# Six-layer decoder with entropy gate, self and cross attention, and feed-forward

A Trainium2 kernel in raw Bass, and a series of changes to it. Each change is traced through the code, then its result is given.

The kernel records instructions for five queues (`pe`, `act`, `dve`, `pool`, `sp`) through `q.put`, which returns a token of semaphore name and count; a later `put` waits for the tokens in its `after` list. Buffers come from rings such as `slot`, `ptslot`, `lnslot`, `csslot` and `bank`, whose `take()` also returns the tokens stored by the last `free`. A prologue computes the gates and the first cross attention, then six layers each run 64 self-attention units, fold the cross weights, and run sixteen cross-attention tiles through `scores`, `normal`, `turn` and `output`. Layer norms and feed-forward run as generator chains that `back.tick()` advances one `yield` at a time between the main steps. Activations stay in `t`, with normalised, split copies in `tn_hi` and `tn_lo`, and a last block writes the output.

## The inputs

The reference program's inputs, by name, type and shape:

~~~text
x: float32 [8, 256, 128]
ctx_512: float32 [8, 64, 64]
mask_BxSxS_ik0: int32 [8, 256, 256]
mask_Bx1xS2_if1: int32 [8, 1, 64]
L0_xattn_Wq: float32 [128, 128]
L0_xattn_Wk: float32 [128, 64]
L0_xattn_Wv: float32 [128, 64]
L0_xattn_Wo: float32 [128, 128]
L0_xattn_gate_w1: float32 [64, 192]
L0_xattn_gate_b1: float32 [64]
L0_xattn_gate_w2: float32 [1, 64]
L0_xattn_gate_b2: float32 [1]
L0_xattn_ent_w: float32 [1, 128]
L0_xattn_ent_b: float32 [1]
L0_xattn_ln_scale: float32 [128]
L0_xattn_ln_bias: float32 [128]
L0_xattn_mem_pos_embed: float32 [1, 64, 128]
L1_xattn_Wq: float32 [128, 128]
L1_xattn_bq: float32 [128]
L1_xattn_Wk: float32 [64, 128]
L1_xattn_bk: float32 [128]
L1_xattn_Wv: float32 [64, 128]
L1_xattn_bv: float32 [128]
L1_xattn_Wo: float32 [128, 128]
L1_xattn_bo: float32 [128]
L2_xattn_norm_g: float32 [128]
L2_xattn_norm_b: float32 [128]
L2_xattn_sa_kv: float32 [6, 128, 2048]
L2_xattn_sa_q: float32 [6, 128, 1024]
L2_xattn_sa_ow: float32 [6, 1024, 128]
L2_xattn_sa_ob: float32 [6, 128]
L2_xattn_ca_kv: float32 [6, 64, 2048]
L2_xattn_ca_q: float32 [6, 128, 1024]
L2_xattn_ca_ow: float32 [6, 1024, 128]
L2_xattn_ca_ob: float32 [6, 128]
L2_xattn_ff_w1: float32 [6, 128, 512]
L2_xattn_ff_b1: float32 [6, 512]
L2_xattn_ff_w2: float32 [6, 512, 128]
L2_xattn_ff_b2: float32 [6, 128]
L2_xattn_pre_g: float32 [6, 128]
L2_xattn_pre_b: float32 [6, 128]
L3_xattn_Wq: float32 [128, 128]
L3_xattn_bq: float32 [128]
L3_xattn_Wk: float32 [64, 128]
L3_xattn_bk: float32 [128]
L3_xattn_Wv: float32 [64, 128]
L3_xattn_bv: float32 [128]
L3_xattn_gamma: float32 [128]
L3_xattn_beta: float32 [128]
~~~

## The kernel

This version passes the check below. Parts that the changes do not touch are left out, as marked.

~~~python
from contextlib import ExitStack
import numpy as np
import concourse.bass as bass
from concourse import mybir
F32 = mybir.dt.float32
F32R = mybir.dt.float32r
BF16 = mybir.dt.bfloat16
I32 = mybir.dt.int32
ALU = mybir.AluOpType
ACT = mybir.ActivationFunctionType
AX = mybir.AxisListType
NB, SEQ, DM = 8, 256, 128
NCTX, DC = 64, 64
TOK = NB * SEQ
NT = TOK // 128
NLAYER, NH, HD, FF = 6, 16, 64, 512
NHP = NH // 2
CK = NB * NCTX
H0 = 16
NG, GT = 4, 4
GTOK = GT * 128
NEG = -float(2 ** 33)
BIG = 3.0e38
COLS = ["gate_b1", "gate_b2", "ent_b", "l1_bq", "l1_bk", "l1_bv", "l3_bq", "l3_bk", "norm_g", "norm_b"]
COL = {n: i for i, n in enumerate(COLS)}
PRE_G, PRE_B, FFB = len(COLS), len(COLS) + NLAYER, len(COLS) + 2 * NLAYER
NCOL = FFB + NLAYER * 4
ROWS = ["ln_scale", "ln_bias", "l1_bo"]
ROWS3 = ["l3_bv", "l3_gamma", "l3_beta"]
ROW = {n: i for r in (ROWS, ROWS3) for i, n in enumerate(r)}
SMALL = [("wq0", 128, 128), ("wk0T", 64, 128), ("wv0", 128, 64), ("wo0T", 128, 128), ("pos0T", 128, 64),
# ... lines 32 to 40 left out
class Queues:
# ... lines 42 to 45 left out
    def put(self, engine, call, after=(), signal=True, by=1, sem=None):
        waits = []
        for s, v in flat(after):
            if v > self.waited[engine].get(s, 0):
                self.waited[engine][s] = v
                waits = [w for w in waits if w[0] != s] + [(s, v)]
        sem = sem or engine
        if signal:
            self.count[sem] = self.count.get(sem, 0) + by
        self.work[engine].append((waits, call, sem if signal else None, by))
        return (sem, self.count.get(sem, 0))
    def run(self, engine, handle, sems):
# ... lines 58 to 63 left out
def flat(after):
    if isinstance(after, tuple) and len(after) == 2 and isinstance(after[0], str):
        return [after]
    out = []
    for a in after:
        out += flat(a)
    return out
# ... lines 71 to 74 left out
    def take(self):
        if all(self.held):
            raise ValueError("every buffer is held")
        while self.held[self.at]:
            self.at = (self.at + 1) % len(self.views)
        i = self.at
        self.held[i] = True
        self.at = (i + 1) % len(self.views)
        return i, self.views[i], self.freed[i]
    def free(self, i, after):
        self.freed[i], self.held[i] = flat(after), False
class Background:
    def __init__(self):
        self.chains = []
    def start(self, chain):
        self.chains.append(chain)
    def tick(self, times=1):
        for _ in range(times):
            for chain in list(self.chains):
                try:
                    next(chain)
                except StopIteration:
                    self.chains.remove(chain)
    def drain(self):
        while self.chains:
            self.tick()
def decoder_kernel(nc, A, out):
    q = Queues(["pe", "act", "dve", "pool", "sp"])
    ctx = ExitStack()
    with ctx:
        def sb(name, shape, dt=F32):
            return ctx.enter_context(nc.sbuf_tensor(name, shape, dt))
        def mm(o, l, r, start=True, stop=True, after=(), signal=False):
            return q.put("pe", lambda e: e.matmul(o, l, r, start=start, stop=stop), after, signal)
# ... lines 109 to 112 left out
        def tr(o, i, after=(), signal=False):
            return q.put("pe", lambda e: e.transpose(o, i, ident[:, :]), after, signal)
        def act(o, i, f=ACT.Copy, bias=0.0, scale=1.0, accum=None, after=()):
            if f == ACT.Copy:
                return q.put("act", lambda e: e.copy(o, i), after)
            if accum is None:
                return q.put("act", lambda e: e.activation(o, i, f, bias=bias, scale=scale), after)
            return q.put("act", lambda e: e.activation(o, i, f, bias=bias, scale=scale, accum_out=accum), after)
        def copy(eng, o, i, after=()):
            if eng == "act":
                return act(o, i, after=after)
            return q.put(eng, lambda e: e.tensor_copy(o, i), after)
        def tt(eng, o, a, b, op, after=()):
            return q.put(eng, lambda e: e.tensor_tensor(o, a, b, op), after)
        def ts(eng, o, a, s1, s2, op0, op1=None, after=()):
            if op1 is None:
                return q.put(eng, lambda e: e.tensor_scalar(o, a, s1, None, op0), after)
            return q.put(eng, lambda e: e.tensor_scalar(o, a, s1, s2, op0, op1), after)
        def stt(o, a, s, b, op0, op1, after=()):
            return q.put("dve", lambda e: e.scalar_tensor_tensor(out=o, in0=a, scalar=s, in1=b, op0=op0, op1=op1), after)
        def red(o, i, op, after=()):
            return q.put("dve", lambda e: e.tensor_reduce(o, i, AX.X, op), after)
        def recip(o, i, after=()):
            return q.put("dve", lambda e: e.reciprocal(o, i), after)
        def fill(eng, o, v, after=()):
            return q.put(eng, lambda e: e.memset(o, v), after)
        def load(o, i, group, after=()):
            return q.put("sp", lambda e: e.dma_start(o, i), after, by=16, sem="ld_" + group)
        def tables(after=()):
            q.put("act", lambda e: e.preload_act_table_set("natural_log_exp_and_others"), after, signal=False)
# ... lines 143 to 182 left out
        psums = [ctx.enter_context(nc.psum_tensor(f"ps{i}", [128, 512], F32)) for i in range(8)]
# ... lines 184 to 194 left out
        S = {}
        back = Background()
        def f(ap):
            return ap.bitcast(F32)
        def col(name):
            return cols[:, COL[name]:COL[name] + 1]
# ... lines 201 to 211 left out
        def small(name, o=so):
            at, r, n = o[name]
            return stage[0:r, at:at + n]
# ... lines 215 to 250 left out
        for a in range(NB // 2):
            v1_read = mm(ps[:, DM * a:DM * a + DM], v1[:, 128 * a:128 * a + 128], small("wo1"), after=[freed, kv1_ready],
                         signal=(a == NB // 2 - 1))
        vw_ready = copy("act", vw, ps[:, :].rearrange("p (a d) -> p a d", a=NB // 2), after=[v1_read])
        bank.free(i, vw_ready)
        for g in range(NG):
            s = slice(GTOK * g, GTOK * g + GTOK)
            tn_ready[g] = split_sb(xT[:, s], tn_hi[:, s], tn_lo[:, s], loaded_xT)
# ... lines 259 to 262 left out
            z2 = copy("dve", entw[:, b, b:b + 1], small("entw"), after=[entw_zero, loaded])
        i, ps, freed = bank.take()
        for b in range(NB):
            last = mm(ps[0:NB, 0:SEQ], entw[:, b, :], xT[:, SEQ * b:SEQ * b + SEQ], b == 0, b == NB - 1,
                      after=[freed, z2, loaded_xT], signal=(b == NB - 1))
        e_bank = i
        def entropy_gate(buf):
            e_l, e_p, e_g = buf[0:NB, 128:384], buf[0:NB, 384:640], buf[0:NB, 640:896]
            e_s, e_1 = buf[0:NB, 64:96], buf[0:NB, 896:1024]
            o8 = fill("pool", e_1, 1.0)
            k = ts("dve", e_l, psums[e_bank][0:NB, 0:SEQ], cols[0:NB, COL["ent_b"]:COL["ent_b"] + 1], None, ALU.add,
                   after=[last, loaded_cols])
            bank.free(e_bank, k)
            k = red(e_s[:, 0:1], e_l, ALU.max, after=[k])
            k = ts("dve", e_l, e_l, e_s[:, 0:1], None, ALU.subtract, after=[k])
            k = act(e_p, e_l, ACT.Exp, accum=e_s[:, 1:2], after=[k])
            yield
            k = recip(e_s[:, 2:3], e_s[:, 1:2], after=[k])
            k = ts("dve", e_p, e_p, e_s[:, 2:3], None, ALU.mult, after=[k])
            k = ts("dve", e_l, e_p, 1e-9, None, ALU.add, after=[k])
            k = act(e_g, e_l, ACT.Ln, after=[k])
            yield
            k = tt("dve", e_g, e_g, e_p, ALU.mult, after=[k])
            k = red(e_s[:, 3:4], e_g, ALU.add, after=[k])
            k = ts("dve", e_s[:, 4:5], e_s[:, 3:4], -1.0, None, ALU.is_lt, after=[k])
            k = ts("dve", e_s[:, 8:16], ident[0:NB, 0:NB], e_s[:, 4:5], None, ALU.mult, after=[k, loaded_id])
            yield
            i, ps, freed = bank.take()
            k = mm(ps[:, 0:NB], e_1, e_s[:, 8:16], after=[freed, k, o8], signal=True)
            k = copy("dve", rmask[:, :], ps[:, 0:NB], after=[k])
            bank.free(i, k)
            S["rmask"] = ts("dve", rinv[:, :], rmask[:, :], -1.0, 1.0, ALU.mult, ALU.add, after=[k])
        def masked_heads(j, buf, src, heads):
            for c, h in enumerate(heads):
                k = ts("pool" if c % 4 == 3 else "dve", buf[:, 128 * c:128 * c + 128], small(src), hmask[:, h:h + 1],
                       None, ALU.mult, after=[slot.freed[j], loaded])
                S["mh", c] = k
            return [S["mh", c] for c in range(len(heads))]
        def store_stack(ps, dst, m, after):
            a = act(dst, ps[:, :], after=[m, after])
            return tt("dve", dst[64:128, :], ps[64:128, :], f(dst[64:128, :]), ALU.subtract, after=[a])
        C_hi = big_hi[:, :].rearrange("p (b h k) -> p b h k", b=NB, h=NH)
        C_lo = big_lo[:, :].rearrange("p (b h k) -> p b h k", b=NB, h=NH)
        Vp = vals[:, :].rearrange("p (b h d) -> p b h d", b=NB, h=NHP)
        j0, buf0, _ = slot.take()
        back.start(entropy_gate(buf0))
        back.tick()
        c_ready = []
        for half in range(2):
            j, WM, _ = slot.take()
            wm = masked_heads(j, WM, "wq0", range(8 * half, 8 * half + 8))
            for c in range(8):
# ... lines 315 to 318 left out
                bank.free(i, k)
                c_ready = [k]
            slot.free(j, m)
            back.tick()
        kT0_read = m
        h_ready = []
# ... lines 325 to 369 left out
        for g in range(NG):
# ... lines 371 to 373 left out
            for b in range(2):
                za = ts("dve", zs[0:64, at + SEQ * b:at + SEQ * b + SEQ], ps[0:64, SEQ * b:SEQ * b + SEQ],
                        gbias[:, 2 * g + b:2 * g + b + 1], None, ALU.add,
                        after=[m, k, jfreed, gate_reads[g - 2] if g >= 2 else []])
            bank.free(i, za)
            z2, s2 = zs[0:64, at:at + GTOK], sg[0:64, at:at + GTOK]
            a = act(s2, z2, ACT.Sigmoid, after=[za, jfreed2])
            h = tt("dve", z2, z2, s2, ALU.mult, after=[a])
            for n in range(GT):
                last_g = mm(gps[:, GT * g + n:GT * g + n + 1], z2[:, 128 * n:128 * n + 128], small("g2"),
                            after=[h, gfreed], signal=(n == GT - 1))
            gate_reads.append(last_g)
        gate_ready = act(gate[:, :], gps[:, 0:NT], ACT.Sigmoid, bias=col("gate_b2"), after=[last_g])
        tables()
        bank.free(gi, gate_ready)
        slot.free(j, last_g)
        slot.free(j2, h)
        back.drain()
        slot.free(j0, [za, S["rmask"]])
        xT_read = [last_g, last, flat(tn_ready), kT0_read, v1_read]
        m01 = ts("dve", lnbuf[:, 1, :], mi, 0.0, None, ALU.not_equal, after=[loaded_m2])
        mrow = ts("dve", maskrow[0:1, :], mi[0:1, :], 0.0, NEG, ALU.is_equal, ALU.mult, after=[loaded_m2, mrow_zero])
        cm = tt("dve", lnbuf[:, 0, :], ctxT, lnbuf[:, 1, :], ALU.mult, after=[m01, mrow, loaded])
        m_parts = split_sb(lnbuf[:, 0, :], mHH[:, :], mLL[:, :], cm)
        lnslot.free(0, m_parts)
        lnslot.free(1, cm)
        def self_mask():
            mask_v = A["mask"].rearrange("(n p) k -> p n k", p=128)
            for n in range(0, NT, 2):
                i, buf, freed = lnslot.take()
                raw = buf.bitcast(I32).rearrange("p (n k) -> p n k", n=2)
                ld = load(raw, mask_v[:, n:n + 2, :], f"mask{i}", after=freed)
                yield
                k = ts("dve", maskb[:, n:n + 2, :], raw, 0.0, NEG, ALU.is_equal, ALU.mult, after=[ld])
                lnslot.free(i, k)
                k = red(rowscale[:, n:n + 2], maskb[:, n:n + 2, :], ALU.max, after=[k])
                S["mask"] = ts("dve", rowscale[:, n:n + 2], rowscale[:, n:n + 2], 0.0, -0.125, ALU.is_equal, ALU.mult,
                               after=[k])
        def values_through(H, after, free_of):
# ... lines 413 to 434 left out
        def cross_tiles(scale, c_ready, v_ready, masked, finish, chain):
            state = {}
            def scores(n):
                b = n // 2
                cs = slice(128 * n, 128 * n + 128)
                j, P, pfreed = slot.take()
                x, _, xfreed = csslot.take()
                subs = []
                for half in range(2):
                    i, ps, freed = bank.take()
                    hs = slice(8 * half, 8 * half + 8)
                    m = mm3(ps[:, :], (tn_hi[:, cs], tn_lo[:, cs]), (C_hi[:, b, hs, :], C_lo[:, b, hs, :]),
                            after=[freed, c_ready, tn_ready[n // GT]], signal=not masked, more=masked)
                    if masked:
                        mr = maskrow[:, NCTX * b:NCTX * b + NCTX].unsqueeze(1).to_broadcast([128, 8, NCTX])
                        m = mm(ps[:, :], ones[:, :], mr, False, True, after=[mrow, ones_set], signal=True)
                    v = ps[:, :].rearrange("p (h k) -> p h k", h=8)
                    k = red(cmx[:, x, hs], v, ALU.max, after=[m, xfreed])
                    k = tt("dve", P[:, 512 * half:512 * half + 512].rearrange("p (h k) -> p h k", h=8), v,
                           cmx[:, x, hs].unsqueeze(2).to_broadcast([128, 8, NCTX]), ALU.subtract, after=[k, pfreed])
                    bank.free(i, k)
                    subs.append(k)
                tn_free[n // GT] = [m]
                S["c_used"] = m
                state[n] = [j, P, x, act(P, P, ACT.Exp, scale=scale, after=[subs])]
            def normal(n):
                j, P, x, a = state[n]
                P3 = P.rearrange("p (h k) -> p h k", h=NH)
                k = red(csum[:, x, :], P3, ALU.add, after=[a])
                k = recip(crec[:, x, :], csum[:, x, :], after=[k])
                k = tt("pool", P3, P3, crec[:, x, :].unsqueeze(2).to_broadcast([128, NH, NCTX]), ALU.mult, after=[k])
                csslot.free(x, k)
                state[n] = [j, P, k]
            def turn(n):
                j, P, p_ready = state[n]
                y, T, tfreed = ptslot.take()
                ev = []
                for half in range(2):
                    i, ps, freed = bank.take()
                    for c in range(4):
                        m = tr(ps[:, 128 * c:128 * c + 128], P[:, 512 * half + 128 * c:512 * half + 128 * c + 128],
                               after=[freed, p_ready], signal=(c == 3))
                    ev.append(copy("act", T[:, 512 * half:512 * half + 512], ps[:, :], after=[m, tfreed]))
                    bank.free(i, ev[-1])
                slot.free(j, m)
                state[n] = [y, T, ev]
            def output(n):
                y, T, ev = state.pop(n)
                i, ps, freed = bank.take()
                for hp in range(NHP):
                    m = mm(ps[:, 0:DM], T[:, 128 * hp:128 * hp + 128], Vp[:, n // 2, hp, :], hp == 0, hp == NHP - 1,
                           after=[freed, ev[hp // 4], v_ready[n // 2]], signal=(hp == NHP - 1))
                ptslot.free(y, m)
                vals_free[n // GT] = [m]
                bank.free(i, finish(n, ps[:, 0:DM], m))
            for n in range(NT + 2):
                if n < NT:
                    scores(n)
                if 1 <= n <= NT:
                    normal(n - 1)
                if n >= 2:
                    turn(n - 2)
                back.tick()
                if n >= 2:
                    output(n - 2)
                    if (n - 2) % GT == GT - 1:
                        back.start(chain((n - 2) // GT))
                back.tick()
        def statistics(srcs, eps, after):
            x, _, xfreed = stslot.take()
            n = len(srcs)
            for c, src in enumerate(srcs):
                k = q.put("dve", bn_call(st[:, x, c, :], src), [after[c], xfreed])
            for c in range(n):
                k2 = q.put("dve", aggr_call(mv[:, x, c, :], st[:, x, c, :]), [k])
            v, y, w = ve[:, x, 0, 0:n], ve[:, x, 1, 0:n], ve[:, x, 2, 0:n]
            k = ts("dve", v, mv[:, x, 0:n, 1], eps, None, ALU.add, after=[k2])
            a = act(y, v, ACT.Ln, after=[k])
            a = act(y, y, ACT.Exp, scale=-0.5, after=[a])
            def newton():
                k = tt("dve", w, v, y, ALU.mult, after=[a])
                k = tt("dve", w, w, y, ALU.mult, after=[k])
                k = ts("dve", w, w, -0.5, 1.5, ALU.mult, ALU.add, after=[k])
                return tt("dve", mv[:, x, 0:n, 1], w, y, ALU.mult, after=[k])
            return x, newton
        def load_bias(l, r, after):
            S["lrows", r] = load(lrows[:, r, :], A["lrows"][l, r:r + 1, :].to_broadcast([128, DM]), f"bias{r}", after)
        def layer_norm(g, gcol, bcol, l, r, keep=False):
            j, buf, jfreed = lnslot.take()
            x, newton = statistics([t[:, GT * g + c, :] for c in range(GT)], 1e-5,
                                   [t_ready[GT * g + c] for c in range(GT)])
            yield
            k = newton()
            xs = []
            for c in range(GT):
                xs.append(ts("dve", buf[:, 128 * c:128 * c + 128], t[:, GT * g + c, :], mv[:, x, c, 0:1],
                             mv[:, x, c, 1:2], ALU.subtract, ALU.mult, after=[k, jfreed]))
            stslot.free(x, xs)
            tv = t[:, GT * g:GT * g + GT, :]
            k = tt("pool", tv, tv, lrows[:, r, :].unsqueeze(1).to_broadcast([128, GT, DM]), ALU.add,
                   after=[S["lrows", r], xs])
            for n in range(GT * g, GT * g + GT):
                t_ready[n] = [k]
            if g == NG - 1 and l + 1 < NLAYER:
                load_bias(l + 1, r, k)
            yield
            i, ps, freed = bank.take()
            for c in range(GT):
                m = tr(ps[:, 128 * c:128 * c + 128], buf[:, 128 * c:128 * c + 128], after=[freed, xs[c]],
                       signal=(c == GT - 1))
            a = act(buf, ps[:, :], ACT.Identity, bias=bcol, scale=gcol, after=[m])
            bank.free(i, a)
            if keep:
                S["kept", g] = (j, buf, a)
            else:
                s = slice(GTOK * g, GTOK * g + GTOK)
                tn_ready[g] = split_sb(buf, tn_hi[:, s], tn_lo[:, s], a, tn_free[g])
                lnslot.free(j, tn_ready[g])
            yield
        norm = (col("norm_g"), col("norm_b"))
        def finish0(n, ps, m):
            if n % GT == 0:
                S["h"] = lnslot.take()
                S["h_done"] = []
            _, buf, freed = S["h"]
            c = n % GT
            k = stt(buf[:, 128 * c:128 * c + 128], ps, gate[:, n:n + 1], t[:, n, :], ALU.mult, ALU.add,
                    after=[m, freed, gate_ready, t_ready[n]])
            S["h_done"].append(k)
            if c == GT - 1:
                S["h_of", n // GT] = (S["h"], S["h_done"])
            return k
        def first_and_second(g):
            (j, buf, _), done = S["h_of", g]
            x, newton = statistics([buf[:, 128 * c:128 * c + 128] for c in range(GT)], 1e-5, [[k] for k in done])
            yield
            k = newton()
            for c in range(GT):
                h = buf[:, 128 * c:128 * c + 128]
                kx = ts("dve", h, h, mv[:, x, c, 0:1], mv[:, x, c, 1:2], ALU.subtract, ALU.mult, after=[k])
            stslot.free(x, kx)
            h3 = buf.rearrange("p (n d) -> p n d", n=GT)
            k = tt("pool", h3, h3, rows[:, ROW["ln_scale"], :].unsqueeze(1).to_broadcast([128, GT, DM]), ALU.mult,
                   after=[kx, loaded_rows])
            k = tt("pool", h3, h3, rows[:, ROW["ln_bias"], :].unsqueeze(1).to_broadcast([128, GT, DM]), ALU.add, after=[k])
            yield
            for b in range(2):
                hb = buf[:, SEQ * b:SEQ * b + SEQ].rearrange("p (n d) -> p n d", n=2)
                tv = t[:, GT * g + 2 * b:GT * g + 2 * b + 2, :]
                e = 2 * g + b
                k2 = ts("dve", hb, hb, rmask[:, e:e + 1], None, ALU.mult, after=[k, S["rmask"]])
                k2 = stt(tv, tv, rinv[:, e:e + 1], hb, ALU.mult, ALU.add, after=[k2])
            lnslot.free(j, k2)
            at = 2048 * g
# ... lines 589 to 620 left out
            for par in range(2):
                n2 = slice(2 * par, 2 * par + 2)
                kz = tt("dve", zp[:, n2, 64 * par:64 * par + 64], P3[:, n2, :],
                        crec[:, x, n2].unsqueeze(2).to_broadcast([128, 2, NCTX]), ALU.mult, after=[k, zero])
            csslot.free(x, kz)
            yield
# ... lines 627 to 631 left out
            yield
            i, ps, freed = bank.take()
            for c in range(GT):
                m = mm(ps[:, 128 * c:128 * c + 128], tT[:, 128 * c:128 * c + 128], vw[:, g, :],
                       after=[freed, e, vw_ready], signal=(c == GT - 1))
            vals_free[g] = [m]
            S["l1_read"] = m
            yield
            tv = t[:, GT * g:GT * g + GT, :]
            k = tt("dve", tv, ps[:, :].rearrange("p (n d) -> p n d", n=GT), tv, ALU.add, after=[m])
            bank.free(i, k)
            k = tt("pool", tv, tv, rows[:, ROW["l1_bo"], :].unsqueeze(1).to_broadcast([128, GT, DM]), ALU.add, after=[k])
            for c in range(GT):
                t_ready[GT * g + c] = [k]
            yield
            yield from layer_norm(g, *norm, 0, 0)
        for r in range(3):
            load_bias(0, r, [])
        back.drain()
        cross_tiles(float(DM // H0) ** -0.5, c_ready, v_ready, False, finish0, first_and_second)
        w_hi = big_hi[:, :].rearrange("p (c b h k) -> p c b h k", c=NHP, b=2, h=2)
        w_lo = big_lo[:, :].rearrange("p (c b h k) -> p c b h k", c=NHP, b=2, h=2)
        V = vals[:, 0:4096].rearrange("p (n e) -> p n e", n=GT)
        oT = vals[:, 4096:8192].rearrange("p (b h k) -> p b h k", b=2, h=NHP)
        hT = vals[:, :].rearrange("p (g c k) -> p g c k", g=NG, c=4)
        w1, w2 = stage[:, 0:512], stage[:, 512:1024]
        def load_self(l, after):
            load(stage[:, 0:1024], A["wqT"][l], "self", after)
            load(stage[:, 1024:2048], A["wkT"][l], "self", after)
            return load(stage[:, 2048:3072], A["wv"][l], "self", after)
        def load_cross(l, after):
            load(stage[:, 0:1024], A["cqT"][l], "cross", after)
            load(stage[:, 1024:1536], A["ckT"][l], "cross", after)
            load(stage[:, 1536:2048], A["cvT"][l], "cross", after)
            return load(stage[:, 2048:3072], A["co"][l], "cross", after)
        def a_slice(h):
            hp, par = h // 2, h % 2
            at = 1024 * (hp // 4) + 512 * par + 128 * (hp % 4)
            return ag_hi[:, at:at + 128], ag_lo[:, at:at + 128]
        def w_project(g, hp, after):
            s = slice(GTOK * g, GTOK * g + GTOK)
            ready = []
            for par in range(2):
                i, ps, freed = bank.take()
                m = mm3(ps[:, :], a_slice(2 * hp + par), (tn_hi[:, s], tn_lo[:, s]),
                        after=[freed, S["A"], tn_ready[g]], signal=True)
                v = ps[:, :].rearrange("p (b k) -> p b k", b=2)
                k = split(v, w_hi[:, hp, :, par, :], w_lo[:, hp, :, par, :], [m, after])
                bank.free(i, k)
                ready.append(k)
            S["w", hp] = ready
            S["A_read"] = m
        def v_project(g, half, n, after):
            i, ps, freed = bank.take()
            cs = slice(GTOK * g + 128 * n, GTOK * g + 128 * n + 128)
            es = slice(512 * half, 512 * half + 512)
            m = mm3(ps[:, :], (tn_hi[:, cs], tn_lo[:, cs]), (wv_hi[:, es], wv_lo[:, es]),
                    after=[freed, S["Wv"], tn_ready[g]], signal=True)
            S["V", half, n] = copy("dve" if n % 2 else "act", V[:, n, es], ps[:, :], after=[m, after])
            bank.free(i, S["V", half, n])
            S["wv_read"] = m
        def ttr(o, i, m, s, acc, after):
            return q.put("dve", lambda e: e.tensor_tensor_reduce(o, i, m, s, BIG, ALU.add, ALU.min, acc), after)
        def unit_scores(g, hp, b):
            j, P, pfreed = slot.take()
            x, _, xfreed = smslot.take()
            P4 = P.rearrange("p (a h k) -> p a h k", a=2, h=2)
            ex = []
            for a in range(2):
                n = GT * g + 2 * b + a
                i, ps, freed = bank.take()
                cs = slice(128 * n, 128 * n + 128)
                m = mm3(ps[:, :], (tn_hi[:, cs], tn_lo[:, cs]), (w_hi[:, hp, b, :, :], w_lo[:, hp, b, :, :]),
                        after=[freed, S["w", hp], tn_ready[g]], signal=True)
                for h in range(2):
                    c = 2 * a + h
                    k = ttr(P4[:, a, h, :], ps[:, 256 * h:256 * h + 256], maskb[:, n, :], rowscale[:, n:n + 1],
                            nmx[:, x, c:c + 1], [m, pfreed, xfreed, S["mask"]])
                    ex.append(act(P4[:, a, h, :], P4[:, a, h, :], ACT.Exp, bias=nmx[:, x, c:c + 1], scale=-1.0,
                                  accum=den[:, x, c:c + 1], after=[k]))
                bank.free(i, k)
            S["scores_read"] = m
            return j, P4, x, ex
        def unit_normal(u):
            j, P4, x, ex = u
            pn = []
            r = recip(rden[:, x, :], den[:, x, :], after=[ex])
            for a in range(2):
                pn.append(tt("pool", P4[:, a, :, :], P4[:, a, :, :],
                             rden[:, x, 2 * a:2 * a + 2].unsqueeze(2).to_broadcast([128, 2, SEQ]), ALU.mult, after=[r]))
            smslot.free(x, pn)
            return j, P4, pn
        def unit_turn(u):
            j, P4, pn = u
            y, T, tfreed = ptslot.take()
            ev = []
            for h in range(2):
                i, ps, freed = bank.take()
                for a in range(2):
                    for kt in range(2):
                        m = tr(ps[:, 256 * kt + 128 * a:256 * kt + 128 * a + 128], P4[:, a, h, 128 * kt:128 * kt + 128],
                               after=[freed, pn[a]], signal=(kt == 1 and a == 1))
                ev.append(copy("dve" if h else "act", T[:, 512 * h:512 * h + 512], ps[:, :], after=[m, tfreed]))
                bank.free(i, ev[-1])
            slot.free(j, m)
            return y, T, ev
        def unit_values(g, hp, b, u):
            y, T, ev = u
            i, ps, freed = bank.take()
            for kt in range(2):
                for h in range(2):
                    e = slice(64 * (2 * hp + h), 64 * (2 * hp + h) + 64)
                    m = mm(ps[64 * h:64 * h + 64, 0:SEQ], V[:, 2 * b + kt, e], T[:, 512 * h + 256 * kt:512 * h + 256 * kt + 256],
                           kt == 0, kt == 1, after=[freed, ev[h], S["V", hp // 4, 2 * b + kt]], signal=(kt == 1))
            ptslot.free(y, m)
            S["v_used", hp // 4] = m
            S["oT", b, hp] = copy("act", oT[:, b, hp, :], ps[:, 0:SEQ], after=[m, S["oT_free", b]])
            bank.free(i, S["oT", b, hp])
        def out_project(g, b):
            i, ps, freed = bank.take()
            for a in range(2):
                for hp in range(NHP):
                    m = mm(ps[:, 128 * a:128 * a + 128], oT[:, b, hp, 128 * a:128 * a + 128], wo[:, hp, :],
                           hp == 0, hp == NHP - 1, after=[freed, S["oT", b, hp], S["Wo"]],
                           signal=(a == 1 and hp == NHP - 1))
            n = GT * g + 2 * b
            tv = t[:, n:n + 2, :]
            k = tt("dve", tv, ps[:, 0:256].rearrange("p (n d) -> p n d", n=2), tv, ALU.add,
                   after=[m, t_ready[n], t_ready[n + 1]])
            bank.free(i, k)
            t_ready[n] = t_ready[n + 1] = [k]
            S["oT_free", b] = m
# ... lines 764 to 767 left out
        def feed_forward(l, g):
            j, xn, x_ready = S["kept", g]
            ev = []
            for c in range(4):
                i, ps, freed = bank.take()
                m = mm(ps[:, :], w1[:, 128 * c:128 * c + 128], xn, after=[freed, S["w12"], x_ready], signal=True)
                bc = cols[:, FFB + 4 * l + c:FFB + 4 * l + c + 1]
                ev.append(act(hT[:, g, c, :], ps[:, :], ACT.Relu, bias=bc, after=[m, vals_free[g]]))
                bank.free(i, ev[-1])
                if c == 1:
# ... lines 778 to 781 left out
            for a in range(GT):
                for c in range(4):
                    m = mm(ps[:, 128 * a:128 * a + 128], hT[:, g, c, 128 * a:128 * a + 128], w2[:, 128 * c:128 * c + 128],
                           c == 0, c == 3, after=[freed, ev[c], S["w12"]], signal=(a == GT - 1 and c == 3))
            tv = t[:, GT * g:GT * g + GT, :]
            k = tt("dve", tv, ps[:, :].rearrange("p (n d) -> p n d", n=GT), tv, ALU.add,
                   after=[m, t_ready[GT * g:GT * g + GT]])
            bank.free(i, k)
            for n in range(GT * g, GT * g + GT):
                t_ready[n] = [k]
            vals_free[g] = [m]
            S["ff_read"] = m
            yield
        def after_cross(l):
            def chain(g):
                yield from layer_norm(g, cols[:, PRE_G + l:PRE_G + l + 1], cols[:, PRE_B + l:PRE_B + l + 1], l, 2, True)
                yield from feed_forward(l, g)
                if l + 1 < NLAYER:
                    yield from layer_norm(g, *norm, l + 1, 0)
            return chain
        back.drain()
        w_free = {hp: [S["c_used"]] for hp in range(NHP)}
        staged = [S["l1_read"], S["Wv"], S["rmask"], c_ready, v1_read, xT_read]
        units = [(g, hp, b) for g in range(NG) for hp in range(NHP) for b in range(2)]
        for l in range(NLAYER):
            S["Wo"] = load(wo[:, :, :], A["wo"][l].rearrange("p (c d) -> p c d", c=NHP), "wo",
                           S["l1_read"] if l == 0 else [S["oT_free", 0], S["oT_free", 1]])
            got_cross = load_cross(l, staged)
            S["oT_free", 0], S["oT_free", 1] = vals_free[2], vals_free[3]
            v_free = [vals_free[0], vals_free[1]]
            w_project(0, 0, w_free[0])
            w_project(0, 1, w_free[1])
            scored, turned = {}, {}
            for n in range(len(units) + 2):
                g, hp, b = units[n] if n < len(units) else (NG, 0, n % 2)
                s = n % 16
                if g < NG:
                    scored[n] = unit_scores(g, hp, b)
                    if b == 1:
                        w_free[hp] = [S["scores_read"]]
                        S["tn_units", g] = S["scores_read"]
                        if g + 1 < NG:
                            w_project(g + 1, hp, w_free[hp])
                    elif g == 0 and hp + 2 < NHP:
                        w_project(0, hp + 2, w_free[hp + 2])
                if n >= 1 and n - 1 in scored:
                    scored[n - 1] = unit_normal(scored[n - 1])
                if n >= 2:
                    moved = unit_turn(scored.pop(n - 2))
                if g == 0 and s < 2:
                    for kt in (2 * s, 2 * s + 1):
                        v_project(0, 0, kt, v_free)
                if 2 <= s < 6 and g < NG:
                    v_project(g, 1, s - 2, [v_free, S.get(("v_used", 1), []) if g else []])
                if 10 <= s < 14 and g + 1 < NG:
                    v_project(g + 1, 0, s - 10, [S["v_used", 0]])
                if 1 <= g < NG and s in (1, 2):
                    out_project(g - 1, s - 1)
                    if s == 2:
                        tn_free[g - 1] = [S["tn_units", g - 1], S["A_read"], S["wv_read"]]
                        back.start(layer_norm(g - 1, *norm, l, 1))
                back.tick()
                if n >= 2:
                    unit_values(*units[n - 2], moved)
                back.tick()
            out_project(NG - 1, 0)
            out_project(NG - 1, 1)
            tn_free[NG - 1] = [S["tn_units", NG - 1], S["A_read"], S["wv_read"]]
            back.start(layer_norm(NG - 1, *norm, l, 1))
            back.tick()
            self_read = [S["v_used", 0], S["v_used", 1], S["oT_free", 0], S["oT_free", 1]]
            qT, kT, vT, co = stage[:, 0:1024], stage[:, 1024:1536], stage[:, 1536:2048], stage[:, 2048:3072]
            done = {}
            for what, lhs, rhs, dst in (("G", kT, qT, ag_hi), ("H", vT, co, ag_lo)):
                done[what] = []
                for par in range(2):
                    for half in range(2):
                        i, ps, freed = bank.take()
                        p = slice(64 * par, 64 * par + 64)
                        for c in range(4):
                            hp = 4 * half + c
                            for o in range(2):
                                m = mm(ps[64 * o:64 * o + 64, 128 * c:128 * c + 128], lhs[p, 64 * hp:64 * hp + 64],
                                       rhs[p, 128 * hp:128 * hp + 128], after=[freed, got_cross],
                                       signal=(c == 3 and o == 1))
                        at = slice(1024 * par + 512 * half, 1024 * par + 512 * half + 512)
                        k = store_stack(ps, dst[:, at], m, [S["A_read"]])
# ... lines 869 to 873 left out
            for h in range(NH):
                par, hp = h % 2, h // 2
                i, ps, freed = bank.take()
                G = ag_hi[:, 1024 * par + 128 * hp:1024 * par + 128 * hp + 128]
                mm(ps[:, :], G, mHH[:, :], True, False, after=[freed, done["G"], m_parts])
                m = mm(ps[:, :], G, mLL[:, :], False, True, signal=True)
                v = ps[:, :].rearrange("p (b k) -> p b k", b=NB)
                k = split(v, C_hi[:, :, h, :], C_lo[:, :, h, :], [m, list(w_free.values())])
                bank.free(i, k)
                c_ready = [k]
                if h % 4 == 3:
                    back.tick()
            v_ready = values_through((ag_lo[:, 0:1024], ag_lo[:, 1024:2048]), done["H"], lambda b: self_read)
            staged = [S["H_read"]]
            if l + 1 < NLAYER:
                staged = [self_weights(stage[:, 0:1024], stage[:, 1024:2048], got, [S["H_read"]])]
                S["Wv"] = split_sb(stage[:, 2048:3072], wv_hi[:, :], wv_lo[:, :], got, S["wv_read"])
            load(w1, A["w1"][l], "w12", staged)
            S["w12"] = load(w2, A["w2"][l], "w12", staged)
            cross_tiles(0.125, c_ready, v_ready, True, finish2, after_cross(l))
            w_free = {hp: [S["c_used"]] for hp in range(NHP)}
            back.drain()
            staged = [S["ff_read"], S["Wv"]]
        load(rows[:, :, :], A["rows3"].rearrange("(o r) d -> o r d", o=1).to_broadcast([128, len(ROWS3), DM]), "last")
        load(ctxT[0:64, :], A["ctxT"], "last", staged)
        got = load(stage[:, 0:n_small3], A["small3"], "last", staged)
        qT3, tT, kT3 = vals[:, 0:TOK], vals[:, TOK:2 * TOK], vals[:, 3 * TOK:3 * TOK + CK]
        v3 = vals[:, 3 * TOK + CK:3 * TOK + 2 * CK].rearrange("p (a d) -> p a d", a=NB // 2)
        wT = vals[:, 2 * TOK:2 * TOK + 4 * SEQ].rearrange("p (a k) -> p a k", a=NB // 2)
        i, ps, freed = bank.take()
        m = mm(ps[:, :], small("wk3", so3), ctxT[0:64, :], after=[freed, got], signal=True)
        k3_ready = act(kT3, ps[:, :], ACT.Identity, bias=col("l3_bk"), after=[m, vals_free])
        bank.free(i, k3_ready)
        i, ps, freed = bank.take()
        for a in range(NB // 2):
            m = mm(ps[:, DM * a:DM * a + DM], ctxT[0:64, 128 * a:128 * a + 128], small("wv3", so3), after=[freed, got],
                   signal=(a == NB // 2 - 1))
        v3_ready = tt("dve", v3, ps[:, :].rearrange("p (a d) -> p a d", a=NB // 2),
                      rows[:, ROW["l3_bv"], :].unsqueeze(1).to_broadcast([128, NB // 2, DM]), ALU.add,
                      after=[m, vals_free, got])
        bank.free(i, v3_ready)
        stores = []
        out_v = out.rearrange("(n p) d -> p n d", p=128)
        def last_block(a):
# ... lines 918 to 948 left out
            for c in range(GT):
                p = slice(64 * (c // 2), 64 * (c // 2) + 64)
                o = (ps if c < 2 else ps2)[:, DM * (c % 2):DM * (c % 2) + DM]
                m = mm(o, wT[p, a, 128 * (c % 2):128 * (c % 2) + 128], v3[p, a, :], after=[freed, freed2, k, e],
                       signal=(c % 2 == 1))
            yield
            j, buf, jfreed = lnslot.take()
            b3 = buf.rearrange("p (n d) -> p n d", n=GT)
            for c, o in enumerate((ps, ps2)):
                r = tt("dve", b3[:, 2 * c:2 * c + 2, :], o[:, 0:256].rearrange("p (n d) -> p n d", n=2),
                       t[:, GT * a + 2 * c:GT * a + 2 * c + 2, :], ALU.add, after=[m, jfreed, t_ready[GT * a]])
            bank.free(i, r)
            bank.free(i2, r)
            x, newton = statistics([buf[:, DM * c:DM * c + DM] for c in range(GT)], 1e-6, [[r]] * GT)
            yield
            k = newton()
            for c in range(GT):
                h = buf[:, DM * c:DM * c + DM]
                kx = ts("dve", h, h, mv[:, x, c, 0:1], mv[:, x, c, 1:2], ALU.subtract, ALU.mult, after=[k])
            stslot.free(x, kx)
            k = tt("dve", b3, b3, rows[:, ROW["l3_gamma"], :].unsqueeze(1).to_broadcast([128, GT, DM]), ALU.mult, after=[kx])
            k = tt("dve", b3, b3, rows[:, ROW["l3_beta"], :].unsqueeze(1).to_broadcast([128, GT, DM]), ALU.add, after=[k])
            s = q.put("sp", store_call(out_v[:, GT * a:GT * a + GT, :], b3), [k], by=16, sem=f"store{a}")
            lnslot.free(j, s)
            stores.append(s)
        for a in range(NG):
            back.start(last_block(a))
            back.tick(3)
        back.drain()
        sems = {n: ctx.enter_context(nc.semaphore("s_" + n)) for n in q.count}
        block = ctx.enter_context(nc.Block())
# ... lines 980 to 996 left out
def bn_call(o, i):
    return lambda e: e.bn_stats(o, i)
def aggr_call(o, i):
    return lambda e: e.bn_aggr(o, i)
def store_call(o, i):
    return lambda e: e.dma_start(o, i)
def layout(inputs):
    g = {k: np.asarray(v) for k, v in inputs.items()}
    def c(a):
        return np.ascontiguousarray(a)
# ... lines 1007 to 1016 left out
    E = NH * HD
# ... lines 1018 to 1020 left out
    A = {
# ... lines 1022 to 1051 left out
def kernel(**inputs):
# ... lines 1053 to 1056 left out
    aps = {n: nc.dram_tensor("in_" + n, a.shape, mybir.dt.from_np(a.dtype), kind="ExternalInput").ap()
           for n, a in arrays.items()}
    out = nc.dram_tensor("out", (TOK, DM), F32, kind="ExternalOutput").ap()
# ... lines 1060 to 1063 left out
~~~

## The check

Each version is built for the chip and then run in the instruction-level simulator with its race detector on. The run must end, and the outputs must be finite and agree with the reference within bounds. A version can fail by a data race (a PSUM bank conflict among them), a semaphore race, a deadlock, NaN or inf, wrong values, a read of memory that it has not written, or a refusal by the build. The simulator fills memory that was never written with NaN and refuses most reads of bytes that still belong to an earlier tile.

## Change 1, to the kernel above

~~~diff
--- before.py
+++ after.py
@@ -487,18 +487,18 @@
                 ptslot.free(y, m)
                 vals_free[n // GT] = [m]
                 bank.free(i, finish(n, ps[:, 0:DM], m))
-            for n in range(NT + 2):
+            for n in range(NT + 3):
+                if 1 <= n <= NT:
+                    normal(n - 1)
                 if n < NT:
                     scores(n)
-                if 1 <= n <= NT:
-                    normal(n - 1)
-                if n >= 2:
+                back.tick()
+                if n >= 3:
+                    output(n - 3)
+                    if (n - 3) % GT == GT - 1:
+                        back.start(chain((n - 3) // GT))
+                if 2 <= n < NT + 2:
                     turn(n - 2)
-                back.tick()
-                if n >= 2:
-                    output(n - 2)
-                    if (n - 2) % GT == GT - 1:
-                        back.start(chain((n - 2) // GT))
                 back.tick()
         def statistics(srcs, eps, after):
             x, _, xfreed = stslot.take()
~~~

The change runs `cross_tiles` one pass longer, with `normal` ahead of `scores` and `output` a pass after `turn`. Two things are to be checked: whether every `take()` on `slot` and `ptslot` finds a free buffer, including takes by chain steps in the tick now between `scores` and `turn`, and whether all sixteen tiles pass each stage in order, with `chain` started only after its group's last `output`.

A tile takes its `slot` buffer in `scores` and frees it in `turn`. At `scores(n)` tiles n-2 and n-1 still hold theirs, so three are in use; the kernel above also has `turn(n - 2)` after `scores(n)` and uses three. `csslot` is eased, because `normal(n - 1)` now frees before `scores(n)` takes. On `ptslot`, `output(n - 3)` frees before `turn(n - 2)` takes, so the tiles hold one. In the tick between, `layer_norm` takes from `lnslot`, `stslot` and `bank`, `feed_forward` from `bank`, and the printed lines of `first_and_second` take from `stslot` and `bank` and return a `csslot`. No chain step printed takes from `slot`, so the three buffers that the kernel above uses are enough.

Passes run 0 to 18. Tiles 0 to 15 meet `scores` in passes 0 to 15, `normal` in 1 to 16, `turn` in 2 to 17 and `output` in 3 to 18. In pass 4g+6 `output(4g+3)` is issued and then `back.start(chain((n - 3) // GT))`, with `vals_free[g]` already that output's last matmul. Group 3 starts in pass 18 and the following `back.drain()` completes it. Every wait names a token already returned by `put`, so no circle can form.

Verdict: it passes the check.

Result: the version passed the check.

## Change 2, on top of change 1

~~~diff
--- before.py
+++ after.py
@@ -488,10 +488,10 @@
                 vals_free[n // GT] = [m]
                 bank.free(i, finish(n, ps[:, 0:DM], m))
             for n in range(NT + 3):
+                if n < NT:
+                    scores(n)
                 if 1 <= n <= NT:
                     normal(n - 1)
-                if n < NT:
-                    scores(n)
                 back.tick()
                 if n >= 3:
                     output(n - 3)
@@ -635,7 +635,7 @@
                 m = mm(ps[:, 128 * c:128 * c + 128], tT[:, 128 * c:128 * c + 128], vw[:, g, :],
                        after=[freed, e, vw_ready], signal=(c == GT - 1))
             vals_free[g] = [m]
-            S["l1_read"] = m
+            S["stage_read"] = m
             yield
             tv = t[:, GT * g:GT * g + GT, :]
             k = tt("dve", tv, ps[:, :].rearrange("p (n d) -> p n d", n=GT), tv, ALU.add, after=[m])
@@ -790,7 +790,7 @@
             for n in range(GT * g, GT * g + GT):
                 t_ready[n] = [k]
             vals_free[g] = [m]
-            S["ff_read"] = m
+            S["stage_read"] = m
             yield
         def after_cross(l):
             def chain(g):
@@ -799,57 +799,60 @@
                 if l + 1 < NLAYER:
                     yield from layer_norm(g, *norm, l + 1, 0)
             return chain
-        back.drain()
         w_free = {hp: [S["c_used"]] for hp in range(NHP)}
-        staged = [S["l1_read"], S["Wv"], S["rmask"], c_ready, v1_read, xT_read]
+        staged = [S["Wv"], S["rmask"], c_ready, v1_read, xT_read]
         units = [(g, hp, b) for g in range(NG) for hp in range(NHP) for b in range(2)]
+        wo_read = []
         for l in range(NLAYER):
-            S["Wo"] = load(wo[:, :, :], A["wo"][l].rearrange("p (c d) -> p c d", c=NHP), "wo",
-                           S["l1_read"] if l == 0 else [S["oT_free", 0], S["oT_free", 1]])
-            got_cross = load_cross(l, staged)
-            S["oT_free", 0], S["oT_free", 1] = vals_free[2], vals_free[3]
             v_free = [vals_free[0], vals_free[1]]
             w_project(0, 0, w_free[0])
             w_project(0, 1, w_free[1])
             scored, turned = {}, {}
-            for n in range(len(units) + 2):
-                g, hp, b = units[n] if n < len(units) else (NG, 0, n % 2)
+            for n in range(len(units) + 3):
+                g, hp, b = units[n] if n < len(units) else (NG, 0, 0)
                 s = n % 16
                 if g < NG:
                     scored[n] = unit_scores(g, hp, b)
-                    if b == 1:
-                        w_free[hp] = [S["scores_read"]]
-                        S["tn_units", g] = S["scores_read"]
-                        if g + 1 < NG:
-                            w_project(g + 1, hp, w_free[hp])
-                    elif g == 0 and hp + 2 < NHP:
-                        w_project(0, hp + 2, w_free[hp + 2])
-                if n >= 1 and n - 1 in scored:
-                    scored[n - 1] = unit_normal(scored[n - 1])
-                if n >= 2:
-                    moved = unit_turn(scored.pop(n - 2))
+                if n == 3:
+                    back.drain()
+                    S["Wo"] = load(wo[:, :, :], A["wo"][l].rearrange("p (c d) -> p c d", c=NHP), "wo",
+                                   [S["stage_read"], wo_read])
+                    S["oT_free", 0], S["oT_free", 1] = vals_free[2], vals_free[3]
+                    got_cross = load_cross(l, [staged, S["stage_read"]])
+                if n >= 3:
+                    unit_values(*units[n - 3], turned.pop(n - 3))
+                if g < NG and b == 1:
+                    w_free[hp] = [S["scores_read"]]
+                    S["tn_units", g] = S["scores_read"]
+                    if g + 1 < NG:
+                        w_project(g + 1, hp, w_free[hp])
+                elif g == 0 and hp + 2 < NHP:
+                    w_project(0, hp + 2, w_free[hp + 2])
                 if g == 0 and s < 2:
                     for kt in (2 * s, 2 * s + 1):
                         v_project(0, 0, kt, v_free)
                 if 2 <= s < 6 and g < NG:
-                    v_project(g, 1, s - 2, [v_free, S.get(("v_used", 1), []) if g else []])
+                    v_project(g, 1, s - 2, [v_free, S["v_used", 1] if g else []])
                 if 10 <= s < 14 and g + 1 < NG:
                     v_project(g + 1, 0, s - 10, [S["v_used", 0]])
-                if 1 <= g < NG and s in (1, 2):
-                    out_project(g - 1, s - 1)
-                    if s == 2:
+                if 1 <= g < NG and s in (2, 3):
+                    out_project(g - 1, s - 2)
+                    if s == 3:
                         tn_free[g - 1] = [S["tn_units", g - 1], S["A_read"], S["wv_read"]]
                         back.start(layer_norm(g - 1, *norm, l, 1))
                 back.tick()
-                if n >= 2:
-                    unit_values(*units[n - 2], moved)
+                if n >= 1 and n - 1 in scored:
+                    scored[n - 1] = unit_normal(scored[n - 1])
+                if n >= 2 and n - 2 in scored:
+                    turned[n - 2] = unit_turn(scored.pop(n - 2))
                 back.tick()
             out_project(NG - 1, 0)
             out_project(NG - 1, 1)
             tn_free[NG - 1] = [S["tn_units", NG - 1], S["A_read"], S["wv_read"]]
             back.start(layer_norm(NG - 1, *norm, l, 1))
             back.tick()
-            self_read = [S["v_used", 0], S["v_used", 1], S["oT_free", 0], S["oT_free", 1]]
+            wo_read = [S["oT_free", 0], S["oT_free", 1]]
+            self_read = [S["v_used", 0], S["v_used", 1], wo_read]
             qT, kT, vT, co = stage[:, 0:1024], stage[:, 1024:1536], stage[:, 1536:2048], stage[:, 2048:3072]
             done = {}
             for what, lhs, rhs, dst in (("G", kT, qT, ag_hi), ("H", vT, co, ag_lo)):
@@ -892,8 +895,9 @@
             S["w12"] = load(w2, A["w2"][l], "w12", staged)
             cross_tiles(0.125, c_ready, v_ready, True, finish2, after_cross(l))
             w_free = {hp: [S["c_used"]] for hp in range(NHP)}
-            back.drain()
-            staged = [S["ff_read"], S["Wv"]]
+            staged = S["Wv"]
+        back.drain()
+        staged = [staged, S["stage_read"]]
         load(rows[:, :, :], A["rows3"].rearrange("(o r) d -> o r d", o=1).to_broadcast([128, len(ROWS3), DM]), "last")
         load(ctxT[0:64, :], A["ctxT"], "last", staged)
         got = load(stage[:, 0:n_small3], A["small3"], "last", staged)
~~~

The change lets background chains run into the next layer's unit loop, draining them at `n == 3`, and delays `unit_values` and `out_project` by one pass. Two things are to be checked: whether `tn_ready[0]`, `tn_ready[1]` and `v_free` hold their final values when the first units read them, and whether the loads into `stage` and `wo` wait for every earlier reader of those buffers.

`chain(g)` starts in pass 4g+6 of `cross_tiles`, with one tick left there and two in each pass to 18: 25 ticks for group 0 and 17 for group 1. The printed yields, counting the one just after `tn_ready[g]` is set, are nine through `first_and_second` and seven through `after_cross`; `vals_free[g]` is set earlier in both. Group 1 has 17 ticks when `v_free` is built and 19 when `w_project(1, 0, ...)` is issued at `n` 1, ten beyond the larger printed count. The unit loop reads `vals_free[2]` and `vals_free[3]` only after the drain at `n == 3`, just before the first `unit_values`. Unless the lines left out of `first_and_second` hold more than ten yields, the values are final.

After that drain `S["stage_read"]` is a matmul issued no earlier than the last `stage` matmul of any chain. The Trainium skill's TensorE page has matmuls complete in program order, so this token covers all four groups; `staged` adds the `Wv` split. `wo_read` holds both closing `out_project` matmuls; in layer 0 it is empty and `S["stage_read"]` stands where `S["l1_read"]` stood. `out_project(g - 1, 0)` at `s` 2 follows `unit_values` of unit 16g-1 in that pass, so `oT` is complete.

Verdict: it passes the check.

Result: the version passed the check.

## Change 3, to the kernel above

~~~diff
--- before.py
+++ after.py
@@ -835,7 +835,7 @@
                     v_project(g, 1, s - 2, [v_free, S.get(("v_used", 1), []) if g else []])
                 if 10 <= s < 14 and g + 1 < NG:
                     v_project(g + 1, 0, s - 10, [S["v_used", 0]])
-                if 1 <= g < NG and s in (1, 2):
+                if g >= 1 and s in (1, 2):
                     out_project(g - 1, s - 1)
                     if s == 2:
                         tn_free[g - 1] = [S["tn_units", g - 1], S["A_read"], S["wv_read"]]
~~~

The change drops the `g < NG` bound from the condition on the `out_project` call in the unit loop, so the passes after the last unit are tested too. Two things are to be checked: whether `oT[:, b]` holds all heads of the group when each `out_project` call reads it, and whether each group's projection is added to `t` exactly once per layer, counting the calls after the loop.

`unit_values(*units[n - 2], moved)` runs at the end of pass n. The last `b` 0 unit of group g-1 is 16g-2, finished in pass 16g, and the last `b` 1 unit is 16g-1, finished in pass 16g+1. `out_project(g - 1, 0)` comes at 16g+1 and `out_project(g - 1, 1)` at 16g+2. So `oT[:, b]` holds all eight head pairs at each call. This includes a call at `n` 65, since unit 62 was finished in pass 64.

The loop is `range(len(units) + 2)`, that is 0 to 65. For `n` 64 and 65, `g` is `NG`, 4, and `s` is 0 and 1. At `n` 65 the test `g >= 1 and s in (1, 2)` is true, and `out_project(3, 0)` is issued. After the loop `out_project(NG - 1, 0)` is issued as well. Each call does `tt("dve", tv, ..., tv, ALU.add, ...)` on `t[:, 12:14]`, ordered by `t_ready`.

Tiles 12 and 13 are batch row 6. Its attention projection is added to the residual twice in each of six layers, with every wait satisfied, so the output for that row is wrong.

Verdict: it gives wrong values.

Result: the version gave wrong values.

~~~text
output 0 (8, 256, 128): relative error 6.534e-02 (under 2e-2 is asked for); farthest at (6, 124, 10): -0.4037613272666931 for -1.2970291376113892
~~~
